# A change to a kernel

A Trainium2 kernel in raw Bass. Each change is traced through the code before it is run; then its result is given, and at the end why.

## The inputs

From the reference program:

~~~python
kernel_name = 'mk_gnn_preln_d2_gnn_r64_05f278'
~~~

The reference program's inputs, by name, type and shape:

~~~text
x: float32 [100000, 64]
src: int32 [50000]
dst: int32 [50000]
edge_type_8: int32 [50000]
L0_gnn_W0: float32 [64, 64]
L0_gnn_b0: float32 [64]
L0_gnn_W1: float32 [64, 64]
L0_gnn_b1: float32 [64]
L0_gnn_W2: float32 [64, 64]
L0_gnn_b2: float32 [64]
L1_gnn_rel_weight: float32 [8, 4, 64, 64]
L1_gnn_attn_vec: float32 [8, 4, 64]
L1_gnn_rel_emb: float32 [8, 64]
~~~

## The kernel

This version passes the check below. Parts that the changes do not touch are left out, as marked.

~~~python
from contextlib import ExitStack
import numpy as np
import concourse.bass as bass
from concourse import mybir
F32 = mybir.dt.float32
BF16 = mybir.dt.bfloat16
I32 = mybir.dt.int32
ALU = mybir.AluOpType
ACT = mybir.ActivationFunctionType
AX = mybir.AxisListType
P = 128
N, E, D, R, H = 100000, 50000, 64, 8, 4
C = 8
EC = -(-E // P)
SC = -(-(EC + 1) // C) * C
assert SC == EC + 1
NCH = SC // C
SLOTS = P * SC
ROWS = SLOTS + N
XW = D + 4
# ... lines 21 to 24 left out
assert 4 * LOOPS + 2 == ND and LASTP * C == N - (ND - 1) * NB
OUTSIDE = float(1 << 23)
MW = H * D + 2 * H
# ... lines 28 to 34 stand in the diff
            return ctx.enter_context(nc.sbuf_tensor(name, shape, dt))
        def psum(name, shape, dt=F32):
            return ctx.enter_context(nc.psum_tensor(name, shape, dt))
        def sem(name):
            return ctx.enter_context(nc.semaphore(name))
# ... lines 40 to 44 left out
        x1slot = dram("x1slot", (SLOTS, D))
        hsrc = dram("hsrc", (SLOTS, D))
        ident = sb("ident", [P, P])
        identb = sb("identb", [P, P], BF16)
# ... lines 49 to 51 left out
        carrym = sb("carrym", [P, P])
# ... lines 53 to 69 left out
        cont = sb("cont", [P, SC])
        ends = sb("ends", [P, SC])
        head = sb("head", [P, SC])
        headend = sb("headend", [P, SC])
# ... lines 74 to 84 left out
        headsum = sb("headsum", [P, MW])
        hpart = sb("hpart", [P, MW])
        idxr = sb("idxr", [P, 2, C], I32)
        datar = sb("datar", [P, 2, C, 4])
        rows = sb("rows", [P, 2, C, XW])
        rows64 = rows[:].rearrange("p v c f -> p (v c f)")[:, 0:2 * C * D].rearrange("p (v c f) -> p v c f", v=2, f=D)
        xd = sb("xd", [P, 4, C, XW])
        lns = sb("lns", [P, 2, 2 * C, 1])
        lnc = sb("lnc", [P, 2, 2 * C, D])
        lnq = sb("lnq", [P, 2, 2 * C, D])
# ... lines 95 to 100 left out
        o1, o2, ox, o3 = (outs[:, n, :, :, :] for n in range(4))
        selfr = sb("selfr", [P, 2, C, XW])
        agg = sb("agg", [P, C, D])
        last = sb("last", [P, D])
        prod = sb("prod", [P, C, MW])
        dsrc = sb("dsrc", [P, C])
        small = sb("small", [P, 12, SC])
# ... lines 108 to 111 left out
        score = sb("score", [P, SC, H])
        dots = sb("dots", [P, 2, SC, H])
        smax = sb("smax", [P, SC, H])
        ex4 = sb("ex4", [P, SC, H])
        edge = sb("edge", [P, H])
        masks = sb("masks", [P, 4, C * P], BF16)
        pairsel = sb("pairsel", [R, 4, P], BF16)
        xm = sb("xm", [P, C, 4 * P])
        twice = dots[:].rearrange("p a c h -> p (a c h)")[:, 0:4 * C * D].rearrange("p (v c f) -> p v c f", v=2, f=2 * D)
        ohT = smax[0:R, :, :].rearrange("p c h -> p (c h)")[:, 0:C * P // 2].bitcast(BF16)
# ... lines 122 to 131 stand in the diff
        s_pad = sem("pads_set")
        s_padv = sem("attention_pad_set")
        s_nodes = sem("nodes_copied")
        s_prep = sem("prep_step")
        s_prepdiag = sem("prep_operand_ready")
        s_prepact = sem("prep_sqrt")
        s_preppe = sem("prep_product")
        s_idx = sem("index_arrays_ready")
        s_turn, s_turn_sp, s_turn_dve = sem("pool_turn"), sem("sp_turn"), sem("dve_turn")
        s_idxr = sem("indices_staged")
        s_rows = [sem(f"rows_gathered{s}") for s in range(2)]
        s_xst = [sem(f"xslot_stored{s}") for s in range(2)]
        s_map = [sem(f"map_scattered{s}") for s in range(2)]
        sems_dense = {}
        for name in ("xc1", "sq1", "var1", "std1", "h0", "h0t_ps", "h0t", "z1", "h1t", "z2", "h2t", "z3",
                     "h3t", "b1", "b2", "b3", "o1", "o2", "x1", "xc2", "sq2", "var2", "std2", "o3", "step"):
            sems_dense[name] = sem("dense_" + name)
        s_xd = [sem(f"dense_x_loaded{u}") for u in range(4)]
        s_dst = [sem(f"dense_stored{v}") for v in range(2)]
        sems_layer = {}
        for name in ("xc1", "sq1", "var1", "std1", "used", "z", "t_ps", "t", "mm", "relu", "back", "u", "xc2", "sq2",
                     "var2", "std2", "o3", "step", "chain_end", "carry"):
            sems_layer[name] = sem("layer_" + name)
        s_self = [sem(f"self_rows_loaded{s}") for s in range(2)]
        s_ust = [sem(f"slots_stored{s}") for s in range(2)]
        s_map_used = sem("row_numbers_made")
        s_loc = [sem(f"attention_rows_loaded{s}") for s in range(2)]
        s_hst = [sem(f"hsrc_stored{s}") for s in range(2)]
        s_out = [sem(f"out_scattered{s}") for s in range(2)]
        sa = {}
# ... lines 162 to 170 stand in the diff
            return v if width is None else v[:, :, 0:width]
        def dense_view(t, first):
            return t[first:first + (ND - 1) * NB, :].rearrange("(k p r) f -> k p r f", p=P, r=C)
        def dense_last(t, first):
            return t[first + (ND - 1) * NB:first + N, :].rearrange("(p r) f -> p r f", r=C)
        def dense_at(t, first, k):
# ... lines 177 to 182 stand in the diff
            def __call__(self, ins):
                self.n += 1
                ins.then_inc(self.semaphore, 1)
                self.eng.wait_ge(self.semaphore, self.base + self.n)
            def restart(self, base):
                self.base, self.n = base, 0
        def bc(ap, shape):
            return ap.broadcast_to(shape)
# ... lines 191 to 244 left out
        def attention_sp(sp):
# ... lines 246 to 252 left out
            def store(i, s):
                t = (NCH - 1) - (2 * i + s)
                sp.wait_ge(s_rows[s], (used(4, i, s) + 1) * (16 * C))
                sp.sem_inc(s_turn_sp, 1)
                sp.dma_start(slots_view(hsrc)[:, bass.ds(t * C, C), :], rows64[:, s, :, :]).then_inc(s_hst[s], 16)
# ... lines 258 to 265 left out
            load(i + 1, 0)
            store(i, 1)
            store(i + 1, 0)
# ... lines 269 to 290 stand in the diff
            def free(i, s):
                if isinstance(i, int) and i == 0:
                    return [(sems_layer["used"], 3 * NCH)]
                return [(sa["used"], 2 * i + s - 1), (s_hst[s], 16 * i)]
# ... lines 295 to 300 stand in the diff
                    pool.wait_ge(s_out[s], i * (16 * C))
                stage(idx_out, k, s)
                pool.wait_ge(sm["o"], k + 1)
                pool.wait_ge(s_idxr, 7 * NCH + k + 1)
                pool.sem_inc(s_turn, 1)
                for c in range(C):
                    pool.indirect_dma_start(out=out[:, :],
# ... lines 308 to 318 stand in the diff
        def score_dve(dve):
            link = Steps(dve, sa["step"])
            PER = C + 5
            def turn(i, s, k):
                t = (NCH - 1) - k
                cols = bass.ds(t * C, C)
                first = isinstance(k, int) and k == 0
                g = rows64[:, s, :, :]
                own = selfr[:, s, :, 0:D]
                dve.wait_ge(s_loc[s], 16 * (i + 1))
                dve.sem_inc(s_turn_dve, 1)
# ... lines 330 to 462 left out
            def turn(i, s, k):
                act.wait_ge(s_rows[s], (used(4, i, s) + 1) * (16 * C))
                nc.scalar.activation(lnq[:, 0, 0:C, :], rows64[:, s, :, :], ACT.Square)
                act.wait_ge(sa["chain"], k + 1)
                nc.scalar.activation(lnq[:, 0, C:2 * C, :], hdb[:], ACT.Square).then_inc(sa["sq"], 1)
                act.wait_ge(sa["ps_t"], k + 1)
                nc.scalar.copy(hT[:, 0, :], bank[0][:])
                nc.scalar.copy(hT[:, 1, :], bank[1][:]).then_inc(sa["t"], 1)
# ... lines 471 to 490 left out
        def score_pe(pe):
            def turn(i, s, k):
# ... lines 493 to 498 left out
                for q in range(4):
                    ins = nc.tensor.transpose(bank[1][:, q * P:(q + 1) * P],
# ... lines 501 to 505 left out
                for a in range(2):
                    for q in range(4):
                        ins = nc.tensor.matmul(bank[2][:, 256 * a + 64 * q:256 * a + 64 * q + 64],
                                               hT[:, a, q * P:(q + 1) * P], avblk[:], start=True, stop=True)
                ins.then_inc(sa["dots"], 1)
            pe.wait_ge(sa["seed"], 1)
            nc.tensor.matmul(bank[5][:, 0:D], carryt[:], last[:], start=True, stop=True).then_inc(sa["seed_ps"], 1)
            turn(0, 0, 0)
            turn(0, 1, 1)
            with pe.Fori(1, NCH // 2) as i:
                turn(i, 0, 2 * i)
                turn(i, 1, 2 * i + 1)
            turn(NCH // 2, 0, NCH - 1)
# ... lines 519 to 552 stand in the diff
                        pe.wait_ge(sm["rawsb"], (t - 1) * 4 + c // 2 + 1)
                    for q in range(4):
                        ins = nc.tensor.matmul(bank[4 + c // 2][:, 256 * (c % 2):256 * (c % 2) + 256],
# ... lines 556 to 755 stand in the diff
                .then_inc(s_nodes, 16)
            sp.wait_ge(s_pad, 5)
# ... lines 758 to 877 left out
        def layer_dve(dve, L):
            sl = sems_layer
            link = Steps(dve, sl["step"])
            LX = (C + 1 + 4 if L > 0 else C + 1 + 4 + 2 + 6)
            LY = (0, 0, 2)[L]
# ... lines 883 to 929 left out
                    nc.vector.tensor_copy(last[:], agg[:, C - 2, :]).then_inc(sl["chain_end"], 1)
# ... lines 931 to 971 left out
            def step(i, s, last_chunk=False):
                t = 2 * i + s
                link.restart(base + first + t * per)
                if s == 0:
                    x_part(i, 1, last_chunk=last_chunk)
                else:
                    x_part(i + 1, 0, last_chunk=last_chunk)
                assert link.n == (lastn if last_chunk else xs), (L, link.n, xs, lastn)
                y_part(i, s)
# ... lines 981 to 1065 left out
            link = Steps(dve, sems_dense["step"])
# ... lines 1067 to 1072 left out
                nc.vector.tensor_copy(o1[:, v, :, :], bank[2][:].rearrange("p (c f) -> p c f", f=D)).then_inc(sd["o1"], 1)
# ... lines 1074 to 1163 left out
            def step(i, u):
                k = 4 * i + u
                not_last = not (isinstance(k, int) and k == ND - 1)
                if not_last:
                    acts_a(k + 1)
                acts_c(k, u, i)
                if not_last:
                    acts_b(k + 1)
                store(k, u)
                if not (isinstance(k, int) and k + 4 >= ND):
                    load(i + 1, u)
# ... lines 1175 to 1301 left out
~~~

## The check

Each version is built for the chip and then run in the instruction-level simulator with its race detector on. The run must end, and the outputs must be finite and agree with the reference within bounds. A version can fail by a data race, a semaphore race, a deadlock, NaN or inf, wrong values, a read of memory that it has not written, or a refusal by the build. The simulator fills memory that was never written with NaN and refuses most reads of bytes that still belong to an earlier tile.

## Change 1, to the kernel above

~~~diff
--- before.py
+++ after.py
@@ -28,7 +28,7 @@
 CURV, MIN_NORM, EPS = 0.01, 1e-10, 1e-6
 MAXNORM = (1.0 - 1e-5) / 0.1
 SQ_FLOOR = 1e-19
-CHAIN = 1
+HEADSTEPS = 8
 def build(nc, x, src, dst, etype, w, b, rel_weight, attn_vec, out):
     with ExitStack() as ctx:
         def sb(name, shape, dt=F32):
@@ -122,10 +122,21 @@
         ohc = smax[:, :, :].rearrange("p c h -> p (c h)")[:, C * P // 2:C * P // 2 + C * R // 2].bitcast(BF16)
         rawsb = hT[:].rearrange("p a b -> p (a b)").rearrange("p (c f) -> p c f", f=H * D)
         sqb = outs[:, 2:4, :, :, :].rearrange("p n v c f -> p (n v c f)").rearrange("p (c f) -> p c f", f=H * D)
-        aggm = xd[:].rearrange("p v c f -> p (v c f)")[:, 0:C * MW].rearrange("p (c f) -> p c f", f=MW)
-        lastm = lnq[:, 1, :, :].rearrange("p c f -> p (c f)")[:, 0:MW]
-        k4 = lnc[:, 1, :, :].rearrange("p c f -> p (c f)")[:, 0:12 * C * H].rearrange("p (n c h) -> p n c h", c=C, h=H)
-        k1 = sb("k1", [P, 6, C])
+        sqa = lnq[:].rearrange("p v c f -> p (v c f)").rearrange("p (c f) -> p c f", f=H * D)
+        aggs = [xd[:].rearrange("p v c f -> p (v c f)")[:, 0:C * MW].rearrange("p (c f) -> p c f", f=MW),
+                small[:].rearrange("p n c -> p (n c)")[:, 4 * SC:4 * SC + C * MW].rearrange("p (c f) -> p c f", f=MW)]
+        headpart = rows[:].rearrange("p v c f -> p (v c f)")[:, 0:C // 2 * MW].rearrange("p (c f) -> p c f", f=MW)
+        upd, updsq = lnc[:, 0, 0:C, :], lnc[:, 1, 0:C, :]
+        scratch = score[:].rearrange("p c h -> p (c h)")
+        CH = C * H
+        def part(first, n):
+            return scratch[:, first:first + n]
+        squares, norms = part(0, 2 * CH + C), part(2 * CH + C, 2 * CH + C)
+        tanh_in, tanh_out = part(4 * CH + 2 * C, CH + C), part(5 * CH + 3 * C, CH + C)
+        logs = part(6 * CH + 4 * C, 3 * CH)
+        ka = [part((9 + n) * CH + 4 * C, CH) for n in range(6)]
+        kb = [part((15 + n) * CH + 4 * C, CH) for n in range(8)]
+        kc = [part((23 + n) * CH + 4 * C, C) for n in range(4)]
         bank = [psum(f"bank{i}", [P, 512]) for i in range(8)]
         s_const = sem("constants_made")
         s_in = sem("inputs_loaded")
@@ -162,9 +173,12 @@
         for name in ("step", "bulk", "chain", "hd", "sq", "ps_t", "t", "dots", "used", "seed", "seed_ps", "bulk_pe",
                      "bulk_op", "bulk_act", "bulk_ln"):
             sa[name] = sem("score_" + name)
+        s_src = [sem(f"message_sources_loaded{s}") for s in range(2)]
+        s_x1 = [sem(f"message_x1_loaded{s}") for s in range(2)]
         sm = {}
-        for name in ("step", "ohc", "oh_ps", "oh", "mask_ps", "mask", "hst", "xm", "raw", "rawsb", "n2", "norm", "tanh", "agg", "aggsq", "N2",
-                     "Nn", "lnt", "n2sum", "N2sum", "tanh_in", "ln", "upd", "updsq", "u2", "un", "ut", "uth", "o", "chain_end", "carry"):
+        for name in ("step", "ohc", "oh_ps", "oh", "mask_ps", "mask", "sources", "xm", "raw", "rawsb", "squares", "log",
+                     "norms", "tanh_in", "tanh", "ln", "scaled", "agg", "aggsq", "upd", "updsq", "head", "headstep",
+                     "o", "chain_end", "carry"):
             sm[name] = sem("msg_" + name)
         def slots_view(t, width=None):
             v = t[0:SLOTS, :].rearrange("(p j) f -> p j f", j=SC)
@@ -177,6 +191,17 @@
             if isinstance(k, int) and k == ND - 1:
                 return dense_last(t, first)
             return dense_view(t, first)[bass.ds(k, 1)].rearrange("k p r f -> (k p) r f")
+        class Marks:
+            def __init__(self, eng, semaphore):
+                self.eng, self.semaphore, self.base, self.n = eng, semaphore, 0, 0
+            def __call__(self, ins):
+                self.n += 1
+                ins.then_inc(self.semaphore, 1)
+                return self.n
+            def wait(self, mark):
+                self.eng.wait_ge(self.semaphore, self.base + mark)
+            def restart(self, base):
+                self.base, self.n = base, 0
         class Steps:
             def __init__(self, eng, semaphore):
                 self.eng, self.semaphore, self.base, self.n = eng, semaphore, 0, 0
@@ -269,22 +294,34 @@
             for s in range(2):
                 sp.wait_ge(s_hst[s], 16 * (NCH // 2 + 1 - s))
             sp.wait_ge(sa["bulk_act"], 5)
-            def load_message(i, s):
+            def load_sources(i, s):
+                t = 2 * i + s
+                if not (isinstance(t, int) and t < 2):
+                    sp.wait_ge(sm["sources"], 2 * t - 2)
+                    sp.sem_inc(s_turn_sp, 1)
+                for half in range(2):
+                    sp.dma_start(twice[:, s, :, D * half:D * half + D], slots_view(hsrc)[:, bass.ds(t * C, C), :]) \
+                        .then_inc(s_src[s], 16)
+            def load_x1(i, s):
                 t = 2 * i + s
                 if not (isinstance(t, int) and t < 2):
                     sp.wait_ge(sm["o"], t - 1)
-                for half in range(2):
-                    sp.dma_start(twice[:, s, :, D * half:D * half + D], slots_view(hsrc)[:, bass.ds(t * C, C), :]) \
-                        .then_inc(s_loc[s], 16)
-                sp.dma_start(selfr[:, s, :, 0:D], slots_view(x1slot)[:, bass.ds(t * C, C), :]).then_inc(s_loc[s], 16)
-            load_message(0, 0)
-            load_message(0, 1)
-            with sp.Fori(1, NCH // 2) as i:
-                load_message(i, 0)
-                load_message(i, 1)
-            load_message(NCH // 2, 0)
-        def rows_loaded(i, s):
-            return 16 * (NCH // 2 + 1 - s) + 48 * (i + 1)
+                    sp.sem_inc(s_turn_sp, 1)
+                sp.dma_start(selfr[:, s, :, 0:D], slots_view(x1slot)[:, bass.ds(t * C, C), :]).then_inc(s_x1[s], 16)
+            load_sources(0, 0)
+            load_sources(0, 1)
+            load_x1(0, 0)
+            load_x1(0, 1)
+            load_sources(1, 0)
+            load_sources(1, 1)
+            with sp.Fori(1, NCH // 2 - 1) as i:
+                for s in range(2):
+                    load_x1(i, s)
+                    load_sources(i + 1, s)
+            load_x1(NCH // 2 - 1, 0)
+            load_sources(NCH // 2, 0)
+            load_x1(NCH // 2 - 1, 1)
+            load_x1(NCH // 2, 0)
         def attention_pool(pool, gather_pass, stage):
             for s in range(2):
                 pool.wait_ge(s_ust[s], dmas(2, NCH // 2 + 1 - s, s))
@@ -295,6 +332,28 @@
             gather_pass(4, row_of_src, table[3], D, ROWS - 1, free, reverse=True, ring=rows64)
             for s in range(2):
                 pool.wait_ge(s_rows[s], used(5, 0, s) * (16 * C))
+            def head_parts(t, s, m=C):
+                if m == C:
+                    pool.wait_ge(sm["agg"], t + 1)
+                else:
+                    pool.wait_ge(sm["chain_end"], 1)
+                pool.sem_inc(s_turn, 1)
+                for half in range(2):
+                    n = min(C // 2, m - half * C // 2)
+                    count = HEADSTEPS * t + half * HEADSTEPS // 2
+                    def then(ins, k):
+                        ins.then_inc(sm["headstep"], 1)
+                        pool.wait_ge(sm["headstep"], count + k)
+                        pool.sem_inc(s_turn, 1)
+                    hb = headend[:, bass.ds(t * C + half * (C // 2), n)].rearrange("p (c k) -> p c k", k=1)
+                    then(nc.gpsimd.tensor_tensor(headpart[:, 0:n, :], aggs[s][:, half * (C // 2):half * (C // 2) + n, :],
+                                                 hb.broadcast_to([P, n, MW]), ALU.mult), 1)
+                    then(nc.gpsimd.tensor_tensor(headpart[:, 0:n - 2, :], headpart[:, 0:n - 2, :], headpart[:, 2:n, :],
+                                                 ALU.add), 2)
+                    then(nc.gpsimd.tensor_tensor(headpart[:, 0, :], headpart[:, 0, :], headpart[:, 1, :], ALU.add), 3)
+                    ins = nc.gpsimd.tensor_tensor(headsum[:], headsum[:], headpart[:, 0, :], ALU.add)
+                    then(ins, 4)
+                nc.gpsimd.sem_inc(sm["head"], 1)
             def scatter(i, s):
                 k = 2 * i + s
                 if not (isinstance(i, int) and i == 0):
@@ -308,11 +367,19 @@
                                             out_offset=bass.IndirectOffsetOnAxis(ap=idxr[:, s, c:c + 1], axis=0),
                                             in_=o1[:, s, c, :], in_offset=None, bounds_check=N - 1,
                                             oob_is_err=False).then_inc(s_out[s], 16)
+            head_parts(0, 0)
+            head_parts(1, 1)
+            head_parts(2, 0)
             scatter(0, 0)
+            head_parts(3, 1)
             scatter(0, 1)
-            with pool.Fori(1, NCH // 2) as i:
-                scatter(i, 0)
-                scatter(i, 1)
+            with pool.Fori(2, NCH // 2) as i:
+                for s in range(2):
+                    head_parts(2 * i + s, s)
+                    scatter(i - 1, s)
+            head_parts(NCH - 1, 0, m=C - 1)
+            scatter(NCH // 2 - 1, 0)
+            scatter(NCH // 2 - 1, 1)
             scatter(NCH // 2, 0)
             for s in range(2):
                 pool.wait_ge(s_out[s], (NCH // 2 + 1 - s) * 16 * C)
@@ -519,34 +586,35 @@
             for n in range(2 * H):
                 pe.wait_ge(sa["bulk_op"], 4 + n + 1)
                 nc.tensor.matmul(bank[5][:, 0:P], ones[:], diag[:], start=True, stop=True).then_inc(sa["bulk_pe"], 1)
+        MASKS = 8
         def message_pe(pe):
-            def mask(t):
-                first = isinstance(t, int) and t == 0
-                if not first:
-                    pe.wait_ge(sm["mask"], 8 * t)
+            def one_hots(t):
+                if not (isinstance(t, int) and t == 0):
+                    pe.wait_ge(sm["mask"], MASKS * t)
                 pe.wait_ge(sm["ohc"], t + 1)
                 bk = bank[2][:].bitcast(BF16)
                 for c in range(C):
-                    ins = nc.tensor.transpose(bk[0:R, c * P:(c + 1) * P],
-                                              ohc[:, c * R:(c + 1) * R], identb[:])
+                    ins = nc.tensor.transpose(bk[0:R, c * P:(c + 1) * P], ohc[:, c * R:(c + 1) * R], identb[:])
                 ins.then_inc(sm["oh_ps"], 1)
-                pe.wait_ge(sm["oh"], t + 1)
-                for n in range(8):
-                    q, half = n // 2, n % 2
-                    if n >= 2:
-                        pe.wait_ge(sm["mask"], 8 * t + n - 1)
-                    nc.tensor.matmul(bank[2 + half][:], pairsel[:, q, :], ohT[:, 512 * half:512 * half + 512],
-                                     start=True, stop=True).then_inc(sm["mask_ps"], 1)
+            def mask(t, n):
+                half, q = n // 4, n % 4
+                if n == 0:
+                    pe.wait_ge(sm["oh"], t + 1)
+                if n >= 2:
+                    pe.wait_ge(sm["mask"], MASKS * t + n - 1)
+                nc.tensor.matmul(bank[2 + n % 2][:], pairsel[:, q, :], ohT[:, 512 * half:512 * half + 512],
+                                 start=True, stop=True).then_inc(sm["mask_ps"], 1)
             def sources(i, s):
                 t = 2 * i + s
-                pe.wait_ge(s_loc[s], rows_loaded(i, s))
+                pe.wait_ge(s_src[s], 32 * (i + 1))
+                if not (isinstance(t, int) and t == 0):
+                    pe.wait_ge(sm["xm"], t * C)
                 for c in range(C):
-                    n = t * C + c
-                    if not (isinstance(n, int) and n < 2):
-                        pe.wait_ge(sm["xm"], n - 1)
-                    two = twice[:, s, c, :]
-                    nc.tensor.transpose(bank[c % 2][:, 0:P], two, ident[:]).then_inc(sm["hst"], 1)
-            def products(t):
+                    ins = nc.tensor.transpose(bank[c // 4][:, c % 4 * P:(c % 4 + 1) * P], twice[:, s, c, :], ident[:])
+                    if c % 4 == 3:
+                        ins.then_inc(sm["sources"], 1)
+            def chunk(i, s, last_mask=False, last_chunk=False):
+                t = 2 * i + s
                 for c in range(C):
                     pe.wait_ge(sm["xm"], t * C + c + 1)
                     if c % 2 == 0 and not (isinstance(t, int) and t == 0):
@@ -556,200 +624,308 @@
                                                xm[:, c, q * P:(q + 1) * P], relw[:, q, :], start=(q == 0), stop=(q == 3))
                     if c % 2 == 1:
                         ins.then_inc(sm["raw"], 1)
+                    if last_chunk:
+                        continue
+                    if c == 1:
+                        one_hots(t + 1)
+                    if c == 6:
+                        sources(i + s, 1 - s)
+                    for n in {2: (0, 1), 4: (2, 3), 5: (4, 5), 6: (6,), 7: (7,)}.get(c, ()):
+                        mask(t + 1, n)
             pe.wait_ge(sa["bulk_act"], 5)
             pe.wait_ge(sa["used"], NCH)
-            mask(0)
+            one_hots(0)
+            for n in range(MASKS):
+                mask(0, n)
             sources(0, 0)
-            mask(1)
-            products(0)
-            def step(i, s):
-                t = 2 * i + s
-                sources(i + s, 1 - s)
-                products(t + 1)
-                if not (isinstance(t, int) and t + 2 >= NCH):
-                    mask(t + 2)
-            step(0, 0)
-            step(0, 1)
-            with pe.Fori(1, NCH // 2 - 1) as i:
-                step(i, 0)
-                step(i, 1)
-            step(NCH // 2 - 1, 0)
-            step(NCH // 2 - 1, 1)
+            chunk(0, 0)
+            chunk(0, 1)
+            with pe.Fori(1, NCH // 2) as i:
+                chunk(i, 0)
+                chunk(i, 1)
+            chunk(NCH // 2, 0, last_chunk=True)
             pe.wait_ge(sm["chain_end"], 1)
-            nc.tensor.matmul(bank[0][:, 0:MW], carrym[:], lastm[:], start=True, stop=True).then_inc(sm["carry"], 1)
+            nc.tensor.matmul(bank[0][:, 0:MW], carrym[:], aggs[0][:, C - 2, :], start=True, stop=True) \
+                .then_inc(sm["carry"], 1)
         def message_act(act):
-            def masks_out(t):
+            def one_hots_in(t):
                 nc.scalar.copy(ohc.rearrange("p (c r) -> p c r", r=R), onehot[:, bass.ds(t * C, C), :]).then_inc(sm["ohc"], 1)
+            def one_hots_out(t):
                 act.wait_ge(sm["oh_ps"], t + 1)
                 nc.scalar.copy(ohT, bank[2][:].bitcast(BF16)[0:R, :]).then_inc(sm["oh"], 1)
-                if not (isinstance(t, int) and t == 0):
+            def mask_out(t, n):
+                half, q = n // 4, n % 4
+                if n == 0 and not (isinstance(t, int) and t == 0):
                     act.wait_ge(sm["xm"], t * C)
-                for n in range(8):
-                    q, half = n // 2, n % 2
-                    act.wait_ge(sm["mask_ps"], 8 * t + n + 1)
-                    nc.scalar.copy(masks[:, q, 512 * half:512 * half + 512], bank[2 + half][:]).then_inc(sm["mask"], 1)
-            def raw_out(t):
-                for m in range(4):
-                    act.wait_ge(sm["raw"], t * 4 + m + 1)
-                    if m == 0 and not (isinstance(t, int) and t == 0):
-                        act.wait_ge(sm["agg"], t)
-                        act.wait_ge(sm["N2"], t)
-                    bk = bank[4 + m][:].rearrange("p (c f) -> p c f", f=H * D)
-                    nc.scalar.activation(sqb[:, 2 * m:2 * m + 2, :], bk, ACT.Square)
-                    nc.scalar.copy(rawsb[:, 2 * m:2 * m + 2, :], bk).then_inc(sm["rawsb"], 1)
-            def root(wait, done, src_, dst_, t):
-                act.wait_ge(sm[wait], t + 1)
-                nc.scalar.activation(dst_, src_, ACT.Ln).then_inc(sm[done], 1)
-                act.wait_ge(sm[done], 2 * t + 1)
-                nc.scalar.activation(dst_, dst_, ACT.Exp, scale=0.5).then_inc(sm[done], 1)
-            def post(t):
-                root("n2", "norm", k4[:, 0, :, :], k4[:, 1, :, :], t)
+                act.wait_ge(sm["mask_ps"], MASKS * t + n + 1)
+                nc.scalar.copy(masks[:, q, 512 * half:512 * half + 512], bank[2 + n % 2][:]).then_inc(sm["mask"], 1)
+            def raw_out(t, m):
+                act.wait_ge(sm["raw"], t * 4 + m + 1)
+                if m == 0 and not (isinstance(t, int) and t == 0):
+                    act.wait_ge(sm["scaled"], t)
+                bk = bank[4 + m][:].rearrange("p (c f) -> p c f", f=H * D)
+                nc.scalar.activation(sqb[:, 2 * m:2 * m + 2, :], bk, ACT.Square)
+                nc.scalar.copy(rawsb[:, 2 * m:2 * m + 2, :], bk).then_inc(sm["rawsb"], 1)
+            def turn(t, stages="AB", ahead=2):
+                if ahead == 2:
+                    one_hots_in(t + 2)
+                act.wait_ge(sm["squares"], t + 1)
+                nc.scalar.activation(norms, squares, ACT.Ln).then_inc(sm["log"], 1)
+                act.wait_ge(sm["log"], t + 1)
+                nc.scalar.activation(norms, norms, ACT.Exp, scale=0.5).then_inc(sm["norms"], 1)
+                if ahead == 2:
+                    one_hots_out(t + 2)
                 act.wait_ge(sm["tanh_in"], t + 1)
-                nc.scalar.activation(k4[:, 2, :, :], k4[:, 3, :, :], ACT.Tanh).then_inc(sm["tanh"], 1)
-                act.wait_ge(sm["agg"], t + 1)
-                nc.scalar.activation(sqb[:], aggm[:, :, 0:H * D], ACT.Square).then_inc(sm["aggsq"], 1)
-                root("N2", "Nn", k4[:, 0, :, :], k4[:, 1, :, :], t)
-                act.wait_ge(sm["lnt"], t + 1)
-                nc.scalar.activation(k4[:, 4, :, :], k4[:, 3, :, :], ACT.Ln, bias=1.0, scale=1.0)
-                nc.scalar.activation(k4[:, 5, :, :], k4[:, 3, :, :], ACT.Ln, bias=1.0, scale=-1.0).then_inc(sm["ln"], 1)
-                act.wait_ge(sm["upd"], t + 1)
-                nc.scalar.activation(lnq[:, 0, 0:C, :], lnc[:, 0, 0:C, :], ACT.Square).then_inc(sm["updsq"], 1)
-                root("u2", "un", k1[:, 0, :], k1[:, 1, :], t)
-                act.wait_ge(sm["ut"], t + 1)
-                nc.scalar.activation(k1[:, 3, :], k1[:, 2, :], ACT.Tanh).then_inc(sm["uth"], 1)
-            masks_out(0)
-            masks_out(1)
-            raw_out(0)
-            def step(t):
-                post(t)
-                if not (isinstance(t, int) and t + 2 >= NCH):
-                    masks_out(t + 2)
-                if not (isinstance(t, int) and t + 1 >= NCH):
-                    raw_out(t + 1)
-            with act.Fori(0, NCH - 2) as t:
-                step(t)
-            step(NCH - 2)
-            step(NCH - 1)
+                nc.scalar.activation(tanh_out, tanh_in, ACT.Tanh).then_inc(sm["tanh"], 1)
+                nc.scalar.activation(logs[:, CH:2 * CH], logs[:, 0:CH], ACT.Ln, bias=1.0, scale=1.0)
+                nc.scalar.activation(logs[:, 2 * CH:3 * CH], logs[:, 0:CH], ACT.Ln, bias=1.0, scale=-1.0) \
+                    .then_inc(sm["ln"], 1)
+                if ahead == 2:
+                    for n in range(4):
+                        mask_out(t + 2, n)
+                if ahead >= 1:
+                    raw_out(t + 1, 0)
+                    raw_out(t + 1, 1)
+                if ahead == 2:
+                    mask_out(t + 2, 4)
+                    mask_out(t + 2, 5)
+                if "A" in stages:
+                    act.wait_ge(sm["agg"], t + 1)
+                    nc.scalar.activation(sqa, aggs_now(t)[:, :, 0:H * D], ACT.Square).then_inc(sm["aggsq"], 1)
+                if ahead >= 1:
+                    raw_out(t + 1, 2)
+                if ahead == 2:
+                    mask_out(t + 2, 6)
+                if ahead >= 1:
+                    raw_out(t + 1, 3)
+                if ahead == 2:
+                    mask_out(t + 2, 7)
+                if "B" in stages:
+                    act.wait_ge(sm["upd"], t)
+                    nc.scalar.activation(updsq, upd, ACT.Square).then_inc(sm["updsq"], 1)
+            slot = [0]
+            def aggs_now(t):
+                return aggs[slot[0]]
+            def turn_in(s, t, **how):
+                slot[0] = s
+                turn(t, **how)
+            for t in range(2):
+                one_hots_in(t)
+                one_hots_out(t)
+                for n in range(6):
+                    mask_out(t, n)
+                    if t == 1 and n == 3:
+                        raw_out(0, 0)
+                        raw_out(0, 1)
+                if t == 1:
+                    raw_out(0, 2)
+                mask_out(t, 6)
+                if t == 1:
+                    raw_out(0, 3)
+                mask_out(t, 7)
+            turn_in(0, 0, stages="A")
+            turn_in(1, 1)
+            with act.Fori(1, NCH // 2 - 1) as i:
+                turn_in(0, 2 * i)
+                turn_in(1, 2 * i + 1)
+            turn_in(0, NCH - 3)
+            turn_in(1, NCH - 2, ahead=1)
+            turn_in(0, NCH - 1, ahead=0)
+            turn_in(1, NCH, stages="B", ahead=0)
+            turn_in(0, NCH + 1, stages="", ahead=0)
         def message_dve(dve):
-            link = Steps(dve, sm["step"])
-            def masked(t):
-                for c in range(C):
-                    n = t * C + c
-                    dve.wait_ge(sm["hst"], n + 1)
-                    dve.wait_ge(sm["mask"], 8 * t + 8)
-                    if c == 0 and not (isinstance(t, int) and t == 0):
-                        dve.wait_ge(sm["raw"], t * 4)
-                    nc.vector.tensor_tensor(xm[:, c, :].rearrange("p (q e) -> p q e", q=4),
-                                            bc(bank[c % 2][:, 0:P].rearrange("p (k e) -> p k e", k=1), [P, 4, P]),
-                                            masks[:, :, c * P:(c + 1) * P], ALU.mult).then_inc(sm["xm"], 1)
-            def q4(n):
-                return k4[:, n, :, :]
+            done = Marks(dve, sm["step"])
+            def masked(t, c):
+                if c % 4 == 0:
+                    dve.wait_ge(sm["sources"], 2 * t + c // 4 + 1)
+                    dve.wait_ge(sm["mask"], MASKS * t + c + 4)
+                if c % 2 == 0 and not (isinstance(t, int) and t == 0):
+                    dve.wait_ge(sm["raw"], (t - 1) * 4 + c // 2 + 1)
+                nc.vector.tensor_tensor(xm[:, c, :].rearrange("p (q e) -> p q e", q=4),
+                                        bc(bank[c // 4][:, c % 4 * P:(c % 4 + 1) * P].rearrange("p (k e) -> p k e", k=1), [P, 4, P]),
+                                        masks[:, :, c * P:(c + 1) * P], ALU.mult).then_inc(sm["xm"], 1)
+            def heads(v):
+                return v.rearrange("p (c h) -> p c h", h=H)
+            def over_features(v):
+                return bc(v.rearrange("p (c h k) -> p c h k", h=H, k=1), [P, C, H, D])
+            def by_head(buf):
+                return buf[:, :, 0:H * D].rearrange("p c (h o) -> p c h o", o=D)
             def factor(t):
                 return bc(small[:, 3, bass.ds(t * C, C)].rearrange("p (c k) -> p c k", k=1), [P, C, H])
-            def post(i, s, t, first=False, last_chunk=False):
-                ext = ex4[:, bass.ds(t * C, C), :]
-                dve.wait_ge(sm["rawsb"], t * 4 + 4)
-                nc.vector.tensor_reduce(q4(6).rearrange("p c h -> p (c h)"), sqb[:].rearrange("p c (h o) -> p (c h) o", o=D),
-                                        AX.X, ALU.add).then_inc(sm["n2sum"], 1)
-                dve.wait_ge(sm["n2sum"], t + 1)
-                nc.vector.tensor_scalar(q4(0), q4(6), SQ_FLOOR, None, ALU.max).then_inc(sm["n2"], 1)
-                dve.wait_ge(sm["norm"], 2 * t + 2)
-                link(nc.vector.tensor_tensor(q4(3), q4(1), factor(t), ALU.mult))
-                nc.vector.tensor_scalar(q4(3), q4(3), MIN_NORM, CURV ** 0.5, ALU.max, ALU.mult).then_inc(sm["tanh_in"], 1)
+            V = nc.vector
+            sqA, sqC, sqB = squares[:, 0:CH], squares[:, CH:CH + C], squares[:, CH + C:]
+            nA, nC, nB = norms[:, 0:CH], norms[:, CH:CH + C], norms[:, CH + C:]
+            tA, tC = tanh_in[:, 0:CH], tanh_in[:, CH:CH + C]
+            thA, thC = tanh_out[:, 0:CH], tanh_out[:, CH:CH + C]
+            def turn(i, s, t, stages="ABC", ahead=True, first=False, last_chunk=False):
+                A, B, Cc = ("A" in stages), ("B" in stages), ("C" in stages)
+                mine, other = aggs[s], aggs[1 - s]
+                if ahead:
+                    for c in range(3):
+                        masked(t + 1, c)
+                if A:
+                    dve.wait_ge(sm["rawsb"], t * 4 + 4)
+                    m = done(V.tensor_reduce(ka[0], sqb.rearrange("p c (h o) -> p (c h) o", o=D), AX.X, ALU.add))
+                    done.wait(m)
+                    V.tensor_scalar(sqA, ka[0], SQ_FLOOR, None, ALU.max).then_inc(sm["squares"], 1)
+                else:
+                    dve.sem_inc(sm["squares"], 1)
+                if B:
+                    wsum, esum = other[:, :, H * D:H * D + H], other[:, :, H * D + H:MW]
+                    b1 = done(V.scalar_tensor_tensor(heads(kb[0]), esum, EPS, wsum, ALU.mult, ALU.add))
+                if ahead:
+                    masked(t + 1, 3)
+                if B:
+                    done.wait(b1)
+                    b1 = done(V.tensor_scalar(kb[0], kb[0], 1e-30, None, ALU.max))
+                if ahead:
+                    masked(t + 1, 4)
+                if B:
+                    done.wait(b1)
+                    b1 = done(V.reciprocal(kb[1], kb[0]))
+                if ahead:
+                    masked(t + 1, 5)
+                dve.wait_ge(sm["norms"], t + 1)
+                if A:
+                    a1 = done(V.tensor_tensor(heads(ka[0]), heads(nA), factor(t), ALU.mult))
+                if B:
+                    done.wait(b1)
+                    b1 = done(V.tensor_tensor(kb[2], nB, kb[1], ALU.mult))
+                if Cc:
+                    ins = V.tensor_scalar(tC, nC, MIN_NORM, CURV ** 0.5, ALU.max, ALU.mult)
+                if A:
+                    done.wait(a1)
+                    ins = V.tensor_scalar(tA, ka[0], MIN_NORM, CURV ** 0.5, ALU.max, ALU.mult)
+                if B:
+                    done.wait(b1)
+                    b1 = done(V.tensor_scalar(kb[2], kb[2], MIN_NORM, None, ALU.max))
+                    done.wait(b1)
+                    b1 = done(V.reciprocal(kb[3], kb[2]))
+                    done.wait(b1)
+                    b1 = done(V.tensor_scalar(kb[3], kb[3], MAXNORM, 1.0, ALU.mult, ALU.min))
+                    done.wait(b1)
+                    b1 = done(V.tensor_tensor(kb[2], kb[2], kb[3], ALU.mult))
+                    done.wait(b1)
+                    b1 = done(V.tensor_scalar(kb[2], kb[2], CURV ** 0.5, MIN_NORM, ALU.mult, ALU.max))
+                    done.wait(b1)
+                    ins = V.tensor_scalar(logs[:, 0:CH], kb[2], 1.0 - 1e-5, None, ALU.min)
+                ins.then_inc(sm["tanh_in"], 1)
+                if ahead:
+                    masked(t + 1, 6)
+                dve.wait_ge(sm["tanh_in"], t + 1)
+                if Cc:
+                    c1 = done(V.reciprocal(kc[0], tC))
+                if B:
+                    b1 = done(V.reciprocal(kb[4], logs[:, 0:CH]))
+                    b2 = done(V.tensor_tensor(kb[5], kb[1], kb[3], ALU.mult))
+                if ahead:
+                    masked(t + 1, 7)
                 dve.wait_ge(sm["tanh"], t + 1)
-                link(nc.vector.tensor_tensor(q4(4), q4(2), q4(2), ALU.mult))
-                link(nc.vector.tensor_scalar(q4(4), q4(4), -1.0, 1.0, ALU.mult, ALU.add))
-                link(nc.vector.tensor_scalar(q4(4), q4(4), EPS, None, ALU.add))
-                link(nc.vector.tensor_tensor(q4(4), q4(4), q4(3), ALU.mult))
-                link(nc.vector.reciprocal(q4(5), q4(4)))
-                link(nc.vector.scalar_tensor_tensor(q4(5), q4(5), 2.0, ext, ALU.mult, ALU.mult))
-                nc.vector.tensor_tensor(prod[:, :, H * D:H * D + H], q4(5), q4(3), ALU.mult)
-                nc.vector.tensor_copy(prod[:, :, H * D + H:MW], ext)
-                link(nc.vector.tensor_tensor(q4(6), q4(5), q4(2), ALU.mult))
-                link(nc.vector.tensor_tensor(q4(6), q4(6), factor(t), ALU.mult))
-                link(nc.vector.tensor_tensor(prod[:, :, 0:H * D].rearrange("p c (h o) -> p c h o", o=D),
-                                             rawsb[:].rearrange("p c (h o) -> p c h o", o=D),
-                                             bc(q4(6).rearrange("p c (h k) -> p c h k", k=1), [P, C, H, D]), ALU.mult))
-                m = C - 1 if last_chunk else C
-                for c in range(m):
-                    if c == 0 and first:
-                        link(nc.vector.tensor_copy(aggm[:, 0, :], prod[:, 0, :]))
-                        continue
-                    before = lastm[:] if c == 0 else aggm[:, c - 1, :]
-                    link(nc.vector.scalar_tensor_tensor(aggm[:, c, :], before, cont[:, bass.ds(t * C + c, 1)], prod[:, c, :],
-                                                        ALU.mult, ALU.add))
-                hb = headend[:, bass.ds(t * C, m)].rearrange("p (c k) -> p c k", k=1)
-                link(nc.vector.tensor_tensor(prod[:, 0:m, :], aggm[:, 0:m, :], bc(hb, [P, m, MW]), ALU.mult))
-                target = headsum if first else hpart
-                link(nc.vector.tensor_reduce(target[:], prod[:, 0:m, :].rearrange("p c f -> p f c"), AX.X, ALU.add))
-                if not first:
-                    link(nc.vector.tensor_tensor(headsum[:], headsum[:], hpart[:], ALU.add))
-                if last_chunk:
-                    nc.vector.tensor_copy(lastm[:], aggm[:, C - 2, :]).then_inc(sm["chain_end"], 1)
-                    dve.wait_ge(sm["carry"], 1)
-                    nc.vector.tensor_tensor(aggm[:, C - 1, :], headsum[:], bank[0][:, 0:MW], ALU.add).then_inc(sm["agg"], 1)
-                else:
-                    nc.vector.tensor_copy(lastm[:], aggm[:, C - 1, :]).then_inc(sm["agg"], 1)
-                dve.wait_ge(sm["aggsq"], t + 1)
-                nc.vector.tensor_reduce(q4(6).rearrange("p c h -> p (c h)"), sqb[:].rearrange("p c (h o) -> p (c h) o", o=D),
-                                        AX.X, ALU.add).then_inc(sm["N2sum"], 1)
-                dve.wait_ge(sm["N2sum"], t + 1)
-                nc.vector.tensor_scalar(q4(0), q4(6), SQ_FLOOR, None, ALU.max).then_inc(sm["N2"], 1)
-                wsum, esum = aggm[:, :, H * D:H * D + H], aggm[:, :, H * D + H:MW]
-                link(nc.vector.scalar_tensor_tensor(q4(7), esum, EPS, wsum, ALU.mult, ALU.add))
-                link(nc.vector.tensor_scalar(q4(7), q4(7), 1e-30, None, ALU.max))
-                link(nc.vector.reciprocal(q4(8), q4(7)))
-                dve.wait_ge(sm["Nn"], 2 * t + 2)
-                link(nc.vector.tensor_tensor(q4(9), q4(1), q4(8), ALU.mult))
-                link(nc.vector.tensor_scalar(q4(9), q4(9), MIN_NORM, None, ALU.max))
-                link(nc.vector.reciprocal(q4(10), q4(9)))
-                link(nc.vector.tensor_scalar(q4(10), q4(10), MAXNORM, 1.0, ALU.mult, ALU.min))
-                link(nc.vector.tensor_tensor(q4(9), q4(9), q4(10), ALU.mult))
-                link(nc.vector.tensor_scalar(q4(9), q4(9), CURV ** 0.5, MIN_NORM, ALU.mult, ALU.max))
-                nc.vector.tensor_scalar(q4(3), q4(9), 1.0 - 1e-5, None, ALU.min).then_inc(sm["lnt"], 1)
-                dve.wait_ge(sm["ln"], t + 1)
-                link(nc.vector.tensor_tensor(q4(4), q4(4), q4(5), ALU.subtract))
-                link(nc.vector.reciprocal(q4(5), q4(3)))
-                link(nc.vector.scalar_tensor_tensor(q4(4), q4(4), 0.5 / H, q4(5), ALU.mult, ALU.mult))
-                link(nc.vector.tensor_tensor(q4(4), q4(4), q4(8), ALU.mult))
-                link(nc.vector.tensor_tensor(q4(4), q4(4), q4(10), ALU.mult))
-                link(nc.vector.tensor_tensor(prod[:, :, 0:H * D].rearrange("p c (h o) -> p c h o", o=D),
-                                             aggm[:, :, 0:H * D].rearrange("p c (h o) -> p c h o", o=D),
-                                             bc(q4(4).rearrange("p c (h k) -> p c h k", k=1), [P, C, H, D]), ALU.mult))
-                nc.vector.tensor_reduce(lnc[:, 0, 0:C, :], prod[:, :, 0:H * D].rearrange("p c (h o) -> p c o h", o=D), AX.X,
-                                        ALU.add).then_inc(sm["upd"], 1)
-                dve.wait_ge(sm["updsq"], t + 1)
-                link(nc.vector.tensor_reduce(k1[:, 4, :], lnq[:, 0, 0:C, :], AX.X, ALU.add))
-                nc.vector.tensor_scalar(k1[:, 0, :], k1[:, 4, :], SQ_FLOOR, None, ALU.max).then_inc(sm["u2"], 1)
-                dve.wait_ge(sm["un"], 2 * t + 2)
-                nc.vector.tensor_scalar(k1[:, 2, :], k1[:, 1, :], MIN_NORM, CURV ** 0.5, ALU.max, ALU.mult).then_inc(sm["ut"], 1)
-                dve.wait_ge(sm["uth"], t + 1)
-                link(nc.vector.reciprocal(k1[:, 4, :], k1[:, 2, :]))
-                link(nc.vector.tensor_tensor(k1[:, 5, :], k1[:, 4, :], k1[:, 3, :], ALU.mult))
-                fb = bc(k1[:, 5, :].rearrange("p (c k) -> p c k", k=1), [P, C, D])
-                link(nc.vector.tensor_tensor(lnc[:, 0, 0:C, :], lnc[:, 0, 0:C, :], fb, ALU.mult))
-                dve.wait_ge(s_loc[s], rows_loaded(i, s))
-                if not (isinstance(i, int) and i == 0):
-                    dve.wait_ge(s_out[s], i * (16 * C))
-                nc.vector.tensor_tensor(o1[:, s, :, :], lnc[:, 0, 0:C, :], selfr[:, s, :, 0:D], ALU.add).then_inc(sm["o"], 1)
-            masked(0)
-            masked(1)
-            link.restart(0)
-            post(0, 0, 0, first=True)
-            start = link.n
-            link.restart(start)
-            masked(2)
-            post(0, 1, 1)
-            per = link.n
-            with dve.Fori(1, NCH // 2) as i:
+                if A:
+                    ext = ex4[:, bass.ds(t * C, C), :]
+                    a1 = done(V.tensor_tensor(ka[0], thA, thA, ALU.mult))
+                    a2 = done(V.tensor_tensor(heads(ka[3]), heads(thA), factor(t), ALU.mult))
+                if Cc:
+                    done.wait(c1)
+                    c1 = done(V.tensor_tensor(kc[1], kc[0], thC, ALU.mult))
+                if A:
+                    done.wait(a1)
+                    a1 = done(V.tensor_scalar(ka[0], ka[0], -1.0, 1.0, ALU.mult, ALU.add))
+                    V.tensor_copy(prod[:, :, H * D + H:MW], ext)
+                    done.wait(a1)
+                    a1 = done(V.tensor_scalar(ka[0], ka[0], EPS, None, ALU.add))
+                if B:
+                    done.wait(b2)
+                    b2 = done(V.tensor_tensor(kb[4], kb[4], kb[5], ALU.mult))
+                if A:
+                    done.wait(a1)
+                    a1 = done(V.tensor_tensor(ka[0], ka[0], tA, ALU.mult))
+                    done.wait(a1)
+                    a1 = done(V.reciprocal(ka[1], ka[0]))
+                if Cc:
+                    done.wait(c1)
+                    c1 = done(V.tensor_tensor(upd, upd, bc(kc[1].rearrange("p (c k) -> p c k", k=1), [P, C, D]), ALU.mult))
+                if A:
+                    done.wait(a1)
+                    a1 = done(V.scalar_tensor_tensor(heads(ka[1]), heads(ka[1]), 2.0, ext, ALU.mult, ALU.mult))
+                if Cc:
+                    dve.wait_ge(s_x1[s], 16 * i)
+                    if not (isinstance(i, int) and i <= 1):
+                        dve.wait_ge(s_out[s], (i - 1) * (16 * C))
+                    done.wait(c1)
+                    V.tensor_tensor(o1[:, s, :, :], upd, selfr[:, s, :, 0:D], ALU.add).then_inc(sm["o"], 1)
+                if A:
+                    done.wait(a1)
+                    a1 = done(V.tensor_tensor(ka[2], ka[1], ka[3], ALU.mult))
+                    V.tensor_tensor(prod[:, :, H * D:H * D + H], heads(ka[1]), heads(tA), ALU.mult)
+                    done.wait(a1)
+                    V.tensor_tensor(by_head(prod), by_head(rawsb), over_features(ka[2]), ALU.mult).then_inc(sm["scaled"], 1)
+                if B:
+                    dve.wait_ge(sm["ln"], t + 1)
+                    b1 = done(V.tensor_tensor(kb[6], logs[:, CH:2 * CH], logs[:, 2 * CH:3 * CH], ALU.subtract))
+                    done.wait(b1)
+                    b1 = done(V.scalar_tensor_tensor(kb[6], kb[6], 0.5 / H, kb[4], ALU.mult, ALU.mult))
+                if A:
+                    dve.wait_ge(sm["scaled"], t + 1)
+                    n = C - 1 if last_chunk else C
+                    for c in range(n):
+                        if c == 0 and first:
+                            ins = V.tensor_copy(mine[:, 0, :], prod[:, 0, :])
+                        else:
+                            before = other[:, C - 1, :] if c == 0 else mine[:, c - 1, :]
+                            ins = V.scalar_tensor_tensor(mine[:, c, :], before, cont[:, bass.ds(t * C + c, 1)], prod[:, c, :],
+                                                         ALU.mult, ALU.add)
+                        if c < n - 1:
+                            done.wait(done(ins))
+                    if last_chunk:
+                        ins.then_inc(sm["chain_end"], 1)
+                        dve.wait_ge(sm["carry"], 1)
+                        dve.wait_ge(sm["head"], NCH)
+                        V.tensor_tensor(mine[:, C - 1, :], headsum[:], bank[0][:, 0:MW], ALU.add).then_inc(sm["agg"], 1)
+                    else:
+                        ins.then_inc(sm["agg"], 1)
+                if B:
+                    done.wait(b1)
+                    dve.wait_ge(sm["head"], t)
+                    b1 = done(V.tensor_tensor(by_head(other), by_head(other), over_features(kb[6]), ALU.mult))
+                    done.wait(b1)
+                    V.tensor_reduce(upd, other[:, :, 0:H * D].rearrange("p c (h o) -> p c o h", o=D), AX.X, ALU.add) \
+                        .then_inc(sm["upd"], 1)
+                if A:
+                    dve.wait_ge(sm["aggsq"], t + 1)
+                    a1 = done(V.tensor_reduce(ka[4], sqa.rearrange("p c (h o) -> p (c h) o", o=D), AX.X, ALU.add))
+                if B:
+                    dve.wait_ge(sm["updsq"], t)
+                    b1 = done(V.tensor_reduce(kc[2], updsq, AX.X, ALU.add))
+                if A:
+                    done.wait(a1)
+                    a1 = done(V.tensor_scalar(sqB, ka[4], SQ_FLOOR, None, ALU.max))
+                if B:
+                    done.wait(b1)
+                    b1 = done(V.tensor_scalar(sqC, kc[2], SQ_FLOOR, None, ALU.max))
+                if A or B:
+                    done.wait(b1 if B else a1)
+            V.memset(squares, 1.0)
+            V.memset(tanh_in, 1.0)
+            V.memset(logs, 0.5)
+            done.wait(done(V.memset(headsum[:], 0.0)))
+            for c in range(C):
+                masked(0, c)
+            turn(0, 0, 0, stages="A", first=True)
+            turn(0, 1, 1, stages="AB")
+            start = done.n
+            turn(1, 0, 2)
+            per = done.n - start
+            turn(1, 1, 3)
+            with dve.Fori(2, NCH // 2) as i:
                 for s in range(2):
-                    t = 2 * i + s
-                    link.restart(start + (t - 1) * per)
-                    masked(t + 1)
-                    post(i, s, t)
-                    assert link.n == per
-            link.restart(start + (NCH - 2) * per)
-            post(NCH // 2, 0, NCH - 1, last_chunk=True)
+                    done.restart(start + (2 * i + s - 2) * per)
+                    turn(i, s, 2 * i + s)
+                    assert done.n == per
+            done.restart(start + (NCH - 3) * per)
+            turn(NCH // 2, 0, NCH - 1, ahead=False, last_chunk=True)
+            turn(NCH // 2, 1, NCH, stages="BC", ahead=False)
+            turn(NCH // 2 + 1, 0, NCH + 1, stages="C", ahead=False)
         @block.sync
         def _(sp):
             sp.dma_start(nodes.rearrange("(a n) f -> a (n f)", a=16), x.rearrange("(a n) f -> a (n f)", a=16)) \
~~~

### Trace

1. The hunks, in order.
   - `CHAIN` becomes `HEADSTEPS = 8`.
   - New aliases: `sqa` on `lnq`, `aggs[0]` on `xd`, `aggs[1]` on `small`, `headpart` on `rows`, `upd`/`updsq` on `lnc`. `squares` … `kc` lie on `score`. `k1`, `k4`, `aggm`, `lastm` go.
   - New semaphores `s_src`, `s_x1` and a reworked `sm` list; new class `Marks`.
   - SP: separate `load_sources` and `load_x1`, replacing `s_loc`/`rows_loaded`.
   - Pool: `head_parts` takes over the headsum reduction and is interleaved with `scatter`.
   - PE: masks, one-hots and sources are interleaved into `chunk`; banks 0-7.
   - ACT: a pipelined `turn` with stages A and B.
   - DVE: stages A (chunk t), B (t-1), C (t-2).

2. Sizes. SC=392, NCH=49, C=8, MW=264, CH=32. `aggs[0]` needs 2112 of 2176 elements. `aggs[1]` covers 1568..3680 of 4704, and `factor` reads row 3, 1176..1568: disjoint. `headpart` needs 1056 of 1088; `sqa` 2048 of 2048. In scratch: squares 0-72, norms 72-144, tanh_in 144-184, tanh_out 184-224, logs 224-320, ka 320-512, kb 512-768, kc from 768 at stride 32 to 872, all within 1568. No overlap.

3. Semaphore count: the `sm` list falls from 31 names to 26, and four new ones come in, so the total drops by one. SBUF shrinks by `k1`. Other users of `small` rows 4-9, `score` and `CHAIN` in unprinted lines cannot be seen.

4. Is everything ACT reads in turn 0 written? `Ln` takes all 72 columns of `squares`, where only `sqA` is fresh. `V.memset(squares, 1.0)`, with `tanh_in` 1.0 and `logs` 0.5, fills the rest, and the following wait on the headsum memset precedes the turn. Ln(1 ± 0.5) is finite. Closed.

5. Marks. Turns 0 and 1 run with base 0; `start` is their count, turn 2 gives `per`, turn 3 continues. In the loop at i=2, s=0 the base is `start + 2*per`, which is right for t=4. For t=48 it is `start + 46*per`, and `(NCH - 3)` is 46. Turn 2 skips only a wait on `s_out`, not a mark. Consistent.

6. SP against its consumers. `load_sources` for t waits `sources >= 2t-2`, two increments per chunk, so chunk t-2 has left its `twice` slot. PE waits `s_src[s] >= 32*(i+1)`. `load_x1` for t waits `o >= t-1`, so chunk t-2 is finished. DVE in stage C at (i,s) uses chunk 2(i-1)+s and waits `16*i`: i loads. Turn 49 asks 16*24 on s=1 and turn 50 asks 16*25 on s=0; `load_x1(23,1)` and `load_x1(24,0)` supply them. SP holding on x1(2) needs DVE turn 2, which needs sources 3, already loaded. src(4) follows, needed in turn 3. No cycle.

7. PE, middle trip t. `one_hots(t+1)` at c=1 waits `mask >= 8(t+1)`, all masks through chunk t, copied in ACT turn t-2, and `ohc >= t+2`, issued at the start of ACT turn t-1. It needs xm for columns 0 and 1, which DVE turn t-1 makes first. ACT `one_hots_out` therefore proceeds before tanh. Masks 0-3 follow c=2 and 4; ACT takes 0-3, raw 0,1, mask 4,5, agg, raw 2, mask 6, raw 3, mask 7. PE emits masks 4,5 after c=5, 6 after c=6, 7 after c=7: the same order.

8. Could ACT's `act.wait_ge(sm["xm"], t * C)` for mask 0 of chunk t+2 hang? In turn t it asks for all of `masked(t+1)`; DVE issues column 7 before its tanh wait and ACT has issued tanh already. `raw_out(t+1, 0)` waits `scaled >= t+1`, reached after norms and tanh of the same turn, both issued. No cycle. Priming t=1 likewise meets PE chunk 0 in order.

9. PSUM. Banks 2/3 alternate; mask n waits `8t+n-1`, so n-2 is copied out, and mask 0 waits `oh`. `sources` writes banks 0/1 only after `xm >= t*C`; the first increment comes after column 3, and PE then writes bank 1 while DVE reads bank 0. Products wait for `rawsb`. In each of banks 4-7 the c-even group closes before the c-odd `start`; the Trainium skill warns that one group's first matmul clears another open group's bits in the same bank, and here none is open. The carry matmul on bank 0 follows `chain_end`, after all `masked`.

10. `aggs` hand-over. Pool reads chunk t-1 in `head_parts(t-1)`; DVE waits `head >= t` before the in-place multiply. ACT's square of that buffer is covered by `aggsq >= t` in the turn before, which also orders the last chain write before stage B's `esum` read. The carry column `other[:, C-1, :]` is read by the chain before stage B scales it. Turn t rewrites chunk t-2's buffer after `head >= t-1`. Ordered.

11. Pool order: hp0, hp1, hp2, sc0, hp3, sc1, then hp4, sc2 … hp47, sc45, hp48, sc46-48. hp(t-1) sits behind sc(t-4), whose `o` comes in turn t-2. For hp48, `chain_end` precedes DVE's wait on `head >= 49`. Step counts: `8*t + 4*half + k`, each waited. With n=3: column 0 += 2, then += 1; n=4 also sums all. `headpart` in `rows` is first written after `agg`, downstream of the stores and reads of `rows64`.

12. Small operands. `squares` of turn 48 and 49 are waited on before the bare `sem_inc`. `norms`, `tanh_out` and `logs` are rewritten by ACT only after a later DVE increment; DVE's write of `logs` in turn t follows `norms >= t+1`, after ACT's earlier Ln. `upd` is scaled after `updsq`, added into `o1` after `s_out >= (i-1)*128`, then rewritten by B. `kb4` and `kb5` are covered by the b2 wait.

13. Arithmetic. `ka[3] = th*factor`, `ka[2] = ka[1]*ka[3]` equals the old product; `kb[4] = (1/arg)*kb[1]*kb[3]` with 0.5/H matches the old chain. Last turns: ACT 46, 47 (ahead=1), 48, 49 "B", 50 "" match DVE's 48, 49, 50.

14. Weighing: no printed line yields a failure. The riskiest new access is stage B's in-place scaling of `other` beside Pool's read, closed by `dve.wait_ge(sm["head"], t)`. What remains is the unseen earlier use of `score` and `small`. The forecast is a pass.

Verdict before the run: it passes the check (chance of passing: 80 in 100).

### Result

The version passed the check.

## Why change 1 passed

A near version produced NaN or inf:

~~~text
NonfiniteError: dt.float32@score_set:[[1568, 128], [1, 72]]_acted has 1 nan elements, 0.010850694444444444%
~~~

From that version to this one:

~~~diff
--- before.py
+++ after.py
@@ -671,7 +671,7 @@
                     one_hots_in(t + 2)
                 act.wait_ge(sm["squares"], t + 1)
-                nc.scalar.activation(squares, squares, ACT.Ln).then_inc(sm["log"], 1)
+                nc.scalar.activation(norms, squares, ACT.Ln).then_inc(sm["log"], 1)
                 act.wait_ge(sm["log"], t + 1)
-                nc.scalar.activation(norms, squares, ACT.Exp, scale=0.5).then_inc(sm["norms"], 1)
+                nc.scalar.activation(norms, norms, ACT.Exp, scale=0.5).then_inc(sm["norms"], 1)
                 if ahead == 2:
                     one_hots_out(t + 2)
~~~

The easiest place to break is the `Ln` over all 72 columns of `squares`, because not every turn rewrites every lane. Before its `Ln`, turn 0 refreshes only `sqA`. Turn 49, with stages "BC", meets `sqA` as turn 48 left it. Turn 50, with "C", also meets old `sqB`. `nc.scalar.activation(norms, squares, ACT.Ln)` leaves `squares` as DVE last wrote it. Stale lanes therefore still hold 1.0 from the memset or a value floored by `SQ_FLOOR`, and their logarithm stays finite.

The near version wrote the logarithm over `squares`. A lane not rewritten then meets `Ln` again. In turn 1 `sqC` holds Ln(1.0) = 0. In turn 49 `sqA` holds turn 48's logarithms, which are negative wherever the floored square is below 1, and the logarithm of a negative number is NaN.

The message names the 72-column `score` view with one NaN, and 1 of 128·72 = 9216 elements is its 0.01085 percent. It names no turn. The zeros of turn 1 would fill 8·128 = 1024 lanes, so one of the last two turns is likely. The deciding rule comes from the code: the input of a full-width `Ln` must survive until DVE rewrites it. The message shows the failure.

On a chip. No chip run of this version is shown, and a pass in the simulator leaves that open.

The trace in hindsight. The forecast was right. Step 4 came nearest to the deciding point: it asked whether every lane that `Ln` reads is filled, and closed this with the memsets. It did so for turn 0 only. It did not follow the stale lanes into turns 49 and 50, nor name `norms` as the separate destination that keeps them positive. Step 12 covered the ordering of the bare `sem_inc`, not the values. Step 14 put the chief risk at `dve.wait_ge(sm["head"], t)`, which is a real guard but not the one the near run tests. Step 5 calls `start` the count of turns 0 and 1, but it also includes the mark of the headsum memset, which changes nothing in the bases. The doubts of steps 3 and 14 about unprinted uses of `score` and `small` caused no failure in this run.

To carry over. When small operands are packed so that one activation covers lanes of several pipeline stages, trace which lanes the first and last turns leave unwritten, and check that the activation does not overwrite its own input there.
